# A change to a kernel

A Trainium2 kernel in raw Bass. Each change is traced through the code before it is run; then its result is given, and at the end why.

## The inputs

From the reference program:

~~~python
kernel_name = 'mk_sandwich_d4_jaxref_r8_c25b3a'
~~~

The reference program's inputs, by name, type and shape:

~~~text
L0_attn_x: float32 [1, 2048, 128]
L0_attn_ln1_w: float32 [128]
L0_attn_ln1_b: float32 [128]
L0_attn_ln2_w: float32 [128]
L0_attn_ln2_b: float32 [128]
L0_attn_time_decay: float32 [128]
L0_attn_time_first: float32 [128]
L0_attn_tmk: float32 [128]
L0_attn_tmv: float32 [128]
L0_attn_tmr: float32 [128]
L0_attn_att_kw: float32 [128, 128]
L0_attn_att_vw: float32 [128, 128]
L0_attn_att_rw: float32 [128, 128]
L0_attn_att_ow: float32 [128, 128]
L0_attn_f_tmk: float32 [128]
L0_attn_f_tmr: float32 [128]
L0_attn_f_kw: float32 [512, 128]
L0_attn_f_rw: float32 [128, 128]
L0_attn_f_vw: float32 [128, 512]
L0_ffn_Win: float32 [128, 64]
L0_ffn_bin_: float32 [64]
L0_ffn_W1: float32 [64, 16]
L0_ffn_b1: float32 [64, 16]
L0_ffn_W2: float32 [64, 16]
L0_ffn_b2: float32 [64]
L0_ffn_Wout: float32 [64, 128]
L0_ffn_bout: float32 [128]
L1_attn_wq: float32 [128, 128]
L1_attn_wk: float32 [128, 128]
L1_attn_wv: float32 [128, 128]
L1_attn_wo: float32 [128, 128]
L1_attn_wg1: float32 [128, 8]
L1_attn_wg2: float32 [8, 128]
L1_attn_norm_w: float32 [128]
L1_ffn_k0: bool [256, 512]
L1_ffn_k1: bool [512, 512]
L1_ffn_k2: bool [512, 128]
L1_ffn_s0: float32 []
L1_ffn_s1: float32 []
L1_ffn_s2: float32 []
L2_attn_in_proj_weight: float32 [3072, 128]
L2_attn_in_proj_bias: float32 [3072]
L2_attn_out_proj_weight: float32 [128, 1024]
L2_attn_out_proj_bias: float32 [128]
L2_ffn_router_w: float32 [64, 128]
L2_ffn_e_bias: float32 [64]
L2_ffn_Wg: float32 [64, 128, 64]
L2_ffn_Wu: float32 [64, 128, 64]
L2_ffn_Wd: float32 [64, 64, 128]
L2_ffn_SWg: float32 [128, 128]
L2_ffn_SWu: float32 [128, 128]
L2_ffn_SWd: float32 [128, 128]
L3_attn_in_proj_w: float32 [512, 128]
L3_attn_conv_w: float32 [256, 1, 4]
L3_attn_conv_b: float32 [256]
L3_attn_x_proj_w: float32 [32, 256]
L3_attn_dt_proj_w: float32 [256, 256]
L3_attn_dt_proj_b: float32 [256]
L3_attn_A_log: float32 [256, 16]
L3_attn_D_param: float32 [256]
L3_attn_out_proj_w: float32 [128, 256]
L3_ffn_gate_w: float32 [16, 128]
L3_ffn_gate_bias: float32 [16]
L3_ffn_w1: float32 [16, 64, 128]
L3_ffn_w2: float32 [16, 128, 64]
L3_ffn_w3: float32 [16, 64, 128]
L3_ffn_ws1: float32 [64, 128]
L3_ffn_ws2: float32 [128, 64]
L3_ffn_ws3: float32 [64, 128]
~~~

## The kernel

This version passes the check below. Parts that the changes do not touch are left out, as marked.

~~~python
from contextlib import ExitStack, contextmanager
import concourse.bass as bass
import numpy as np
from concourse import mybir
P = 128
T = 2048
N = 512
CHUNKS = T // N
TILES = N // P
PAD = 4
LEAD = 3
F32 = mybir.dt.float32
F32R = mybir.dt.float32r
BF16 = mybir.dt.bfloat16
U8 = mybir.dt.uint8
ALU = mybir.AluOpType
ACT = mybir.ActivationFunctionType
AX_X = mybir.AxisListType.X
LAYERS = 8
NORMS = ["pre0", "ln1", "ln2", "post5", "pre6", "post6", "pre7", "post7"]
NORM = {name: i for i, name in enumerate(NORMS)}
ACT_SQUARES = ["ln2", "rms", "post2", "post3", "post4", "post5", "post6", "post7"]
POOL_SQUARES = ["pre0", "ln1", "pre3", "pre4", "pre5", "pre6", "pre7"]
CENTRED = (1, 2, 3, 4, 6)
ROOTS = [("post", 0, 0), ("pre", 1, 0), ("post", 0, 1), ("pre", 1, 1), ("post", 0, 2), ("post", 1, 0),
         ("pre", 1, 2), ("pre", 2, 0), ("post", 0, 3), ("pre", 1, 3), ("post", 1, 1), ("pre", 2, 1),
         ("post", 1, 2), ("pre", 2, 2), ("post", 1, 3), ("pre", 2, 3)]
FRONT_ROOTS = len(ROOTS)
ROOTS += [("rms", 2, 0), ("post", 2, 0), ("rms", 2, 1), ("rms", 2, 2), ("pre", 3, 0), ("post", 2, 1), ("post", 2, 2),
          ("pre", 3, 1), ("rms", 2, 3), ("pre", 3, 2), ("post", 2, 3), ("pre", 3, 3)]
SETTLED = len(ROOTS)
ROOTS += [("post", 3, 0), ("pre", 4, 0), ("post", 3, 1), ("post", 4, 0), ("pre", 4, 1), ("pre", 5, 0), ("post", 3, 2),
          ("post", 4, 1), ("pre", 4, 2), ("pre", 5, 1), ("post", 3, 3), ("post", 4, 2), ("pre", 4, 3), ("pre", 5, 2),
          ("post", 4, 3), ("pre", 5, 3)]
CENTRES = [(2, 0), (2, 1), (2, 2), (2, 3), (3, 0), (3, 1), (4, 0), (3, 2), (4, 1), (3, 3), (4, 2), (4, 3)]
SQUARED = [("rms", 0), ("post2", 0), ("rms", 1), ("rms", 2), ("post2", 1), ("post2", 2), ("rms", 3), ("post2", 3),
           ("post3", 0), ("post3", 1), ("post4", 0), ("post3", 2), ("post4", 1), ("post3", 3), ("post4", 2), ("post4", 3)]
ADDED = [(2, 0), (2, 1), (2, 2), (2, 3), (3, 0), (3, 1), (4, 0), (3, 2), (4, 1), (3, 3), (4, 2), (4, 3)]
HIDDEN = [(3, 0), (3, 1), (3, 2), (3, 3), (4, 0), (4, 1), (5, 0), (4, 2), (5, 1), (4, 3), (5, 2), (5, 3)]
CENTRE_BANKS = (1, 2, 1, 3) + (1, 3) * 4
COMB_BANK = 2
TURNS = [(0, c) for c in range(CHUNKS)] + [(r, c) for half in ((0, 1), (2, 3)) for r in range(1, 5) for c in half]
TURNS += [(5, c) for c in range(CHUNKS)]
SLOTS = (1, 0, 2, 3, 1, 0)
TURNS7 = [(r, c) for half in ((0, 1), (2, 3)) for r in range(9) for c in half]
FIRST7 = 33
TURN7 = 4 * FIRST7
LAST7 = [TURNS7.index((8, c)) for c in range(CHUNKS)]
HALF_LOADED = (None, "row_loaded0", "row_loaded1", "row_loaded2", "row_loaded3")
TURN_BANKS = (2, 3, 6, 7)
ROWS_BEFORE = (512, 512, 64, 64)
ROOTS5 = [("post", 0), ("post", 1), ("post", 2), ("pre", 0), ("post", 3), ("pre", 1), ("pre", 2), ("pre", 3)]
SETUP = {name: i + 1 for order in (("bias_bank", "nam_wc_bank", "nam_bias_bank", "wo_bank", "wg_bank", "mo_bank"),
                                   ("bias_ready", "nam_wc", "nam_bias", "mo_ready"),
                                   ("zeroed", "rest_ready", "decay_negated", "nam_setup", "wo_read", "setup2",
                                    "f_setup")) for i, name in enumerate(order)}
FR_BANKS = (0, 1, 2, 5)
FK_BANKS = (4, 3)
FV_BANK, NAM_S_BANK, CENTRE_BANK = 0, 1, 7
ROOT_BANKS = (5, 6)
NAM_BANKS = (2, 3, 4, 0)
Q_BANKS = (7, 1)
BIG = 1e30
C_BANK = 5
DA_BANKS = (2, 3, 6)
# ... lines 66 to 72 stand in the diff
    [("kw", 128), ("vw", 128), ("rw", 128), ("ow", 128), ("frw", 128), ("fkw", 512), ("fvw", 512),
     ("vec", 12)],
    [("win", 128), ("wout", 128), ("w1", 8), ("b1", 8), ("w2", 8), ("bin", 1), ("b2", 1), ("bout", 1)],
    [("wq", 128), ("wk", 128), ("wv", 1024), ("wg1", 8), ("wg2", 128), ("wo", 128), ("norm_w", 1),
     ("head_sum", 1024), ("head_mean", 128)],
    [("s", 3)],
    [("wv", 1024), ("wo", 1024), ("bv", 8), ("bo", 1)],
    [("router", 64), ("bias", 64), ("before", 64)],
    [("wx", 256), ("conv", 8), ("wz", 256), ("wbc", 192), ("wdt", 512), ("wout", 256),
     ("conv_b", 2), ("dt_b", 2), ("a_log", 32), ("d", 2)],
    [("router", 16), ("bias", 16), ("before", 64)],
]
AT = []
for _cols in LAYOUT:
    _at, _o = {}, 0
    for _name, _w in _cols:
        _at[_name] = (_o, _o + _w)
        _o += _w
    AT.append(_at)
WIDTH = [sum(w for _, w in cols) for cols in LAYOUT]
PAIR = 3 * 128
DERIVED = 1024
ARENA = [4 * 1024, 4 * 1024]
def cols(c, off=0, n=N):
    return bass.ds(c * N + off, n) if not isinstance(c, int) else slice(c * N + off, c * N + off + n)
class Chain:
    def __init__(self, eng, sem):
        self.eng, self.sem, self.n, self.reg = eng, sem, 0, 0
    def __call__(self, ins):
        ins.then_inc(self.sem, 1)
        self.n += 1
    def wait(self, but=0):
        self.eng.wait_ge(self.sem, self.reg + (self.n - but))
    @contextmanager
    def each(self, count, per):
        start, reg = self.n, self.reg
        with self.eng.Fori(0, count) as i:
            self.reg = reg + i * per
            yield i
        assert self.n - start == per, (self.n - start, per)
        self.reg = reg
        self.n = start + count * per
def x_at(layer):
    return CHUNKS * (layer - 2) if layer else 0
def h_at(layer):
    return CHUNKS * (layer - 2) if layer else 0
def x_count(layer, c):
    return CHUNKS + ADDED.index((layer, c)) + 1
def h_count(layer, c):
    if 3 <= layer <= 5:
        return CHUNKS + HIDDEN.index((layer, c)) + 1
    return h_at(layer) + c + 1
def centred_count(layer, c):
# ... lines 126 to 156 left out
def sandwich(nc, x, out, weights, bools, moe0, moe1, consts, selectors, rope):
    ctx = ExitStack()
    with ctx:
        def sb(name, shape, dt=F32):
            return ctx.enter_context(nc.sbuf_tensor(name, shape, dt))
        names = """w_loaded bools_loaded tables_loaded consts_loaded x_loaded pair_loaded0 pair_loaded1
# ... lines 163 to 172 left out
            za_ready dt_bank dt_ready dl_ready du_ready bc_bank bc_step dt_clipped bcp_ready b_copied
            cb_bank da_ready db_ready hs_done hc_ready hc_pool c_loaded0 c_loaded1 sum_done carry_saved x_parts dut_bank x_bank
            x_hi_ready x_split gu_hi_ready gu_split d_hi_ready d_split hh_ready hl_ready sc_copied qr_ready
            a1_split a2_split yg_ready sum_ready back_ready setup_bank setup_read setup_done c_read comb_in
# ... lines 177 to 198 left out
        ps = ctx.enter_context(nc.psum_tensor("ps", [P, 8, N], F32))
        ident, centring, averaging = (const[:, i * 128:(i + 1) * 128] for i in range(3))
        sel_bc = sel
        def W(layer, name, a=0, b=None):
            lo, hi = AT[layer][name]
            return arena[layer % 2][:, lo + a:(hi if b is None else lo + b)]
# ... lines 205 to 208 left out
        def turned(a, n_experts):
            per_bank = N // n_experts
            at = (a % per_bank) * n_experts
            return ps[:, 4 + a // per_bank, at:at + n_experts]
# ... lines 213 to 267 left out
        w7_hi = [parts[:, home, at * PAIR:(at + 1) * PAIR] for home, at in split7]
        w7_lo = [parts[:, home, (at + 1) * PAIR:(at + 2) * PAIR] for home, at in split7]
# ... lines 270 to 296 left out
        def decays(step, i):
            return inflow(step)[:, i, :] if step in BY_PE else flow_bank(step, i)
        def flow(step, i):
            return flow_bank(step, i) if step in BY_PE else inflow(step)[:, i, :]
# ... lines 301 to 304 left out
        def du_turned(c, a, i):
            at = c % 2 * 1024 + a * 2 * P + i * P
            return g[:, 8, at:at + P]
        def b_diag(step):
            use = BY_PE.index(step) % 2
# ... lines 310 to 317 left out
        def c_copy(step):
            k = BY_POOL.index(step) % 2
            return sq[:, k * N:(k + 1) * N]
        def by_pool(step):
            return sum(k <= step for k in BY_POOL)
        def by_dve(step):
            return step + 1 - by_pool(step)
        def by_pe(step):
            return sum(k <= step for k in BY_PE)
# ... lines 327 to 330 left out
        def diag_parts(step):
            return 3 + 5 * (step // 16) + BY_PE.index(step) % 3 + 1
        block = ctx.enter_context(nc.Block())
        @block.sync
        def _(sp):
# ... lines 336 to 341 left out
            for layer in range(LAYERS):
# ... lines 343 to 348 left out
                if layer == 5:
                    sp.wait_ge(s["setup_done"], SETUP["f_setup"])
# ... lines 351 to 364 left out
                if layer == 4:
                    sp.dma_start(sel[:, :, :], selectors[:, 0:32, :]).then_inc(s["tables_loaded"], 16)
                if layer == 2:
                    sp.dma_start(g[:, 10:12, 0:T], rope[:, :, :]).then_inc(s["tables_loaded"], 16)
                if layer == 6:
# ... lines 370 to 372 left out
                    def load_c(k):
                        step = BY_POOL[k]
# ... lines 375 to 380 left out
                    for step in range(STEPS):
# ... lines 382 to 388 left out
                        if step not in BY_PE:
# ... lines 390 to 394 left out
                        if step - 6 in BY_POOL[:-2]:
                            load_c(by_pool(step - 6) + 1)
                if layer == 7:
# ... lines 398 to 402 left out
                    for half in range(2):
# ... lines 404 to 407 left out
                        for r in range(1, 9):
# ... lines 409 to 413 left out
                            if use == 3:
                                sp.wait_ge(s["hs_done"], 2 * STEPS)
                            for j in range(2):
                                row = 64 + 2 * (r - 1) + j
                                sp.dma_start(coef7[use % 4][64 * j:64 * j + 64, :],
                                             coef_dram[row:row + 1, 2 * half * N:2 * (half + 1) * N]
# ... lines 420 to 423 left out
                if layer == 5:
# ... lines 425 to 439 left out
                    def load_half(r, half):
                        for j in range(2):
                            row = 2 * (r - 1) + j
                            sp.dma_start(coef_half(r)[64 * j:64 * j + 64, :],
                                         coef_dram[row:row + 1, 2 * half * N:2 * (half + 1) * N].to_broadcast([64, 2 * N]))\
# ... lines 445 to 483 left out
        def _(pe):
            def mm(o, lhsT, rhs, start=True, stop=True, **kw):
                return nc.tensor.matmul(o, lhsT, rhs, start=start, stop=stop, **kw)
            def centre(base, src, bank, ready="y_ready"):
                for c in range(CHUNKS):
                    pe.wait_ge(s[ready], base + c + 1)
                    mm(ps[:, bank + c, :], centring, src(c)).then_inc(s["centred"], 1)
# ... lines 491 to 521 left out
            mm(ps[:, 7, 1:2], W(0, "rw"), W(0, "vec", 1, 2)).then_inc(s["setup_bank"], 1)
            pe.wait_ge(s["w_loaded"], 32)
            mm(ps[:, 7, 256:257], W(1, "wout")[0:64], W(1, "b2")[0:64]).then_inc(s["setup_bank"], 1)
# ... lines 525 to 534 left out
            pe.wait_ge(s["setup_done"], SETUP["rest_ready"])
            pe.wait_ge(s["mixed_ready"], 1)
            k_of(0)
            for c in range(CHUNKS):
# ... lines 539 to 541 left out
                if c == CHUNKS - 1:
                    pe.wait_ge(s["setup_read"], SETUP["bias_ready"])
                    pe.wait_ge(s["setup_read"], SETUP["nam_wc"])
# ... lines 545 to 551 left out
            def ln2_centre(c):
                pe.wait_ge(s["x1_ready"], c + 1)
                mm(ps[:, 4 + c, :], centring, G(5, c)).then_inc(s["centred"], 1)
# ... lines 555 to 590 left out
            def centre0(c):
# ... lines 592 to 594 left out
                mm(ps[:, CENTRE_BANK, :], centring, y[:, cols(c)]).then_inc(s["centred"], 1)
# ... lines 596 to 601 left out
            def nam_s(c):
                pe.wait_ge(s["h_of1"], c + 1)
                if c == 0:
                    pe.wait_ge(s["setup_read"], SETUP["nam_bias"])
# ... lines 606 to 608 left out
            def nam(c, first, end):
                if c == 0:
                    pe.wait_ge(s["setup_done"], SETUP["nam_setup"])
                if c == 1:
                    pe.wait_ge(s["relu_ready"], 4 * CHUNKS)
                if c == 3 and first == 0:
                    pe.wait_ge(s["fv_used"], CHUNKS)
                    pe.wait_ge(s["setup_done"], SETUP["setup2"])
# ... lines 617 to 637 left out
            def weights_of_2():
                pe.wait_ge(s["fv_used"], CHUNKS)
                mm(ps[:, NAM_BANKS[3], 0:128], W(2, "wo"), centring)
                nc.tensor.transpose(ps[0:8, NAM_BANKS[3], 128:256], W(2, "wg1"), ident).then_inc(s["setup_bank"], 1)
            def weights_of_gate():
                pe.wait_ge(s["setup_done"], SETUP["wo_read"])
                mm(ps[:, NAM_BANKS[3], 256:384], wg1_t[0:8], W(2, "wg2")[0:8]).then_inc(s["setup_bank"], 1)
# ... lines 645 to 654 left out
            mm(ps[:, NAM_S_BANK, 0:1], centring, nam_bias_of).then_inc(s["setup_bank"], 1)
# ... lines 656 to 790 left out
            def comb_centred():
                pe.wait_ge(s["comb_ready"], 1)
                mm(ps[:, COMB_BANK, 256:384], comb_t, centring)
                mm(ps[:, COMB_BANK, 384:385], centring, comb_sum).then_inc(s["comb_bank"], 1)
# ... lines 795 to 895 left out
            def experts(layer, n_experts, pairs, order, r0):
                pe.wait_ge(s["x_ready"], x_at(layer) + CHUNKS)
                pe.wait_ge(s["x_split"], CHUNKS * (order + 2))
                def product(o, slot, at, hi, lo, start=True, stop=True):
                    hi_w, lo_w = w_hi[slot][:, at:at + 128], w_lo[slot][:, at:at + 128]
# ... lines 901 to 924 left out
                def coef_turn(half):
# ... lines 926 to 928 left out
                    for c in (2 * half, 2 * half + 1):
                        for a in range(TILES):
                            at = (c * TILES + a) * n_experts
                            last = nc.tensor.transpose(ps[0:n_experts, TURN_BANKS[c], a * P:(a + 1) * P],
                                                       y[:, at:at + n_experts], ident)
# ... lines 934 to 959 left out
                    for k in (0, 1):
                        round_of(2 * i + (2 * begun + r0 + 2 + k), 1 - k, (k,))
                round_of(r0 + pairs, 1, (0,), True)
                down_product(4 * (r0 + pairs) + 1, 1, 1, False, True)
                centre5(0)
                down_product(4 * (r0 + pairs) + 2, 2, 1, False, True)
                centre5(1)
                down_product(4 * (r0 + pairs) + 3, 3, 1, False, True)
                var5("post", 0)
                centre5(2)
                var5("post", 1)
                centre5(3)
            def centre5(c):
                pe.wait_ge(s["y_ready"], y_before(5) + c + 1)
                mm(ps[:, c, :], centring, y[:, cols(c)]).then_inc(s["centred"], 1)
            def var5(kind, c):
                if kind == "post":
                    pe.wait_ge(s["sq_act"], CHUNKS * ACT_SQUARES.index("post5") + c + 1)
                else:
                    pe.wait_ge(s["sq_pool"], CHUNKS * POOL_SQUARES.index("pre6") + c + 1)
                    pe.wait_ge(s["rstd_ready"], root5_count("post", c))
                mm(ps[:, 4 + c, :], averaging, sq[:, cols(c)]).then_inc(s["var_ready"], 1)
            def xs(c):
                h(6, c)
                for i in range(2):
                    mm(ps[:, 4 * i + c, :], W(6, "wx", i * 128, i * 128 + 128), H(c)).then_inc(s["in_bank"], 1)
            experts(5, 64, 32, 0, 0)
            pe.wait_ge(s["w_loaded"], 7 * 16)
            var5("post", 2)
            var5("pre", 0)
            var5("post", 3)
            var5("pre", 1)
            xs(0)
            var5("pre", 2)
            xs(1)
            var5("pre", 3)
            xs(2)
            xs(3)
            for c in range(CHUNKS):
                pe.wait_ge(s["xs_ready"], 2 * c + 2)
                for i in range(2):
                    mm(ps[:, 4 * i + c, :], W(6, "wz", i * 128, i * 128 + 128), H(c)).then_inc(s["in_bank"], 1)
            for c in range(CHUNKS):
                pe.wait_ge(s["za_ready"], 4 * c + 4)
                for k in range(2):
                    last = mm(ps[0:96, c, :], W(6, "wbc", k * 96, k * 96 + 96), G(k, c), k == 0, k == 1)
                last.then_inc(s["bc_bank"], 1)
                for i in (1, 0):
                    if i == 0:
                        pe.wait_ge(s["b_copied"], c + 1)
                    for k in range(2):
                        last = mm(ps[:, 4 * i + c, :],
# ... lines 1012 to 1024 stand in the diff
                        at = 256 + (c * TILES + a) * 16
                        last = mm(ps[:, 0, at:at + 16], bc_whole[:, c * N + a * P:c * N + (a + 1) * P], ident[0:96, 0:16])
                last.then_inc(s["dut_bank"], 1)
            def du_into(bank, c, half):
                for a in (2 * half, 2 * half + 1):
                    for i in range(2):
                        at = (a % 2 * 2 + i) * P
# ... lines 1032 to 1037 stand in the diff
                    pe.wait_ge(s["x_ready"], x_at(7) + c - 1)
                if half:
                    pe.wait_ge(s["x_parts"], turned_parts(c, 1))
                du_into(4, c, half)
            def inflow_by_pe(step):
                c = step // 16
                pe.wait_ge(s["x_parts"], diag_parts(step))
                for i in range(2):
                    pe.wait_ge(s["hs_done"], 2 * step + i - 2)
                    for a in range(TILES):
                        last = mm(flow(step, i)[:, a * P:(a + 1) * P], du_turned(c, a, i),
                                  b_diag(step)[:, a * P:(a + 1) * P])
                    last.then_inc(s["x_bank"], 1)
            def spread_c(step):
                if step % 16 == 0:
                    pe.wait_ge(s["bcp_ready"], step // 16 + 1)
                if step:
                    pe.wait_ge(s["hc_ready"], by_dve(step) - 1)
                mm(ps[:, C_BANK, :], row(step % 16 + 16), bc_rows[:, cols(step // 16)]).then_inc(s["cb_bank"], 1)
            def sum_n(step):
                if step % 16 == 0:
                    at_least(pe, s["yg_ready"], step // 16)
                if step % 16 in D_STEPS:
                    i = D_STEPS.index(step % 16)
                    mm(ps[:, i, :], diag_d[:, i, :], G(i, step // 16), False, False, skip_group_check=True)
                if step in BY_POOL:
                    pe.wait_ge(s["hc_pool"], by_pool(step))
                else:
                    pe.wait_ge(s["hc_ready"], by_dve(step))
                for i in range(2):
                    last = mm(ps[:, i, :], ident, with_c(step)[:, i, :], step % 16 == 0, step % 16 == 15,
# ... lines 1069 to 1078 stand in the diff
                if c:
                    pe.wait_ge(s["x_ready"], x_at(7) + c)
                if c < 3:
                    pe.wait_ge(s["x_parts"], turned_parts(min(c + 1, 3), 2))
                for k in range(2):
                    last = mm(centred7(c), wout_centred[:, k * 128:k * 128 + 128], G(2 + k, c), k == 0, k == 1)
                last.then_inc(s["centred"], 1)
            def post6_var(c):
                pe.wait_ge(s["sq_act"], post6_count(ACT_SQUARES.index("post6"), c))
                if 0 < c < 3:
                    pe.wait_ge(s["sc_clipped"], 2 + c)
                mm(variance7(c), averaging, squares7).then_inc(s["var_ready"], 1)
            def pre7_var(c):
                pe.wait_ge(s["sq_act"], pre7_count(ACT_SQUARES.index("post6"), c))
                mm(variance7(c), averaging, squares7).then_inc(s["var_ready"], 1)
            def router7(c):
                h(7, c)
                for a in range(TILES):
                    last = mm(variance7(c)[:, 16 * a:16 * a + 16], normed[:, c * N + a * P:c * N + (a + 1) * P],
                              W(7, "router"))
                last.then_inc(s["sc_bank"], 1)
            def coef_turned7(c):
                bank = ps[:, c, :]
                pe.wait_ge(s["coef_ready"], 3 + c // 2)
                if c < 2:
                    pe.wait_ge(s["yg_ready"], CHUNKS)
                else:
                    pe.wait_ge(s["sc_clipped"], 6)
                for a in range(TILES):
                    at = (c % 2 * TILES + a) * 16
                    last = nc.tensor.transpose(bank[0:16, a * P:(a + 1) * P], coef_out7(c // 2)[:, at:at + 16], ident)
                last.then_inc(s["ct_bank"], 1)
            pe.wait_ge(s["w_loaded"], 16 * LAYERS)
            for step in range(STEPS):
                c, n = step // 16 - 1, step % 16
                if step + 1 in BY_PE:
                    inflow_by_pe(step + 1)
                if step - 3 in BY_POOL:
                    sum_n(step - 3)
                if step >= 2 and step - 2 not in BY_POOL:
# ... lines 1119 to 1128 stand in the diff
                    if n == 13 and c < 2:
# ... lines 1130 to 1137 stand in the diff
                mm(o, hi_w, lo, False, False, skip_group_check=True)
                return mm(o, lo_w, hi, False, stop, skip_group_check=True)
            def gate_up7(n):
                r, c = TURNS7[n]
                gb, ub = (4, 5) if n % 2 == 0 else (7, 6)
                pe.wait_ge(s["gu_split"], FIRST7 + r + 1)
                pe.wait_ge(s["x_split"], CHUNKS * 2 + c + 1)
                if n == 0:
                    pe.wait_ge(s["x_ready"], x_at(7) + 3)
                    pe.wait_ge(s["hc_ready"], by_dve(STEPS - 1))
                elif n == 1:
                    pe.wait_ge(s["sc_clipped"], 5)
                    pe.wait_ge(s["hs_done"], 2 * STEPS)
                else:
                    pe.wait_ge(s["sg_ready"], TURN7 + n - 1)
                product7(ps[:, gb, :], r, 0, x7_hi[:, cols(c)], x7_lo[:, cols(c)]).then_inc(s["g_bank"], 1)
                if n >= 2:
                    pe.wait_ge(s["hid_ready"], TURN7 + n - 1)
                product7(ps[:, ub, :], r, 128, x7_hi[:, cols(c)], x7_lo[:, cols(c)]).then_inc(s["u_bank"], 1)
            def down7(n):
                r, c = TURNS7[n]
                pe.wait_ge(s["hl_ready"], TURN7 + n + 1)
                if r == 0:
                    pe.wait_ge(s["ct_ready"], CHUNKS + 2 * (c // 2 + 1))
                product7(ps[:, c, :], r, 256, hid_hi[:, cols(n % 4)], hid_lo[:, cols(n % 4)], r == 0, r == 8)\
                    .then_inc(s["e_done"], 1)
            def centre7(c):
                pe.wait_ge(s["y_ready"], y_before(7) + c + 1)
                mm(ps[:, c, :], centring, y[:, cols(c)]).then_inc(s["centred"], 1)
            def post7_var(c):
                pe.wait_ge(s["sq_act"], CHUNKS * (ACT_SQUARES.index("post6") + 2) + c + 1)
                if c == 0:
                    pe.wait_ge(s["sg_ready"], TURN7 + len(TURNS7))
                    pe.wait_ge(s["hid_ready"], TURN7 + len(TURNS7))
                mm(ps[:, 4 + c, :], averaging, sq[:, cols(c)]).then_inc(s["var_ready"], 1)
            sum_n(STEPS - 2)
            sum_n(STEPS - 1)
            gate_up7(0)
            out_of(3)
            router7(2)
            post6_var(3)
            gate_up7(1)
            pre7_var(3)
            coef_turned7(0)
            coef_turned7(1)
            router7(3)
            for n in range(2, len(TURNS7)):
                gate_up7(n)
                if n >= 3:
                    down7(n - 3)
                if n == 14:
                    coef_turned7(2)
# ... lines 1190 to 1209 left out
        def _(act):
            chain = Chain(act, s["act_chain"])
            def f(o, i, func, **kw):
                return nc.scalar.activation(o, i, func, **kw)
# ... lines 1214 to 1233 left out
            act.wait_ge(s["setup_done"], SETUP["zeroed"])
            for c in range(CHUNKS):
                act.wait_ge(s["raw_ready"], c + 1)
                f(y[:, cols(c)], ps[:, c, :], ACT.Copy).then_inc(s["y_ready"], 1)
            act.wait_ge(s["w_loaded"], 16)
            f(small[:, 15:16], W(0, "vec", 10, 11), ACT.Exp).then_inc(s["decay_ready"], 1)
            act.wait_ge(s["setup_done"], SETUP["rest_ready"])
            for w, k in (("kw", 4), ("vw", 5), ("rw", 6)):
                f(now_w[w], W(0, w), ACT.Copy, scale=W(0, "vec", k, k + 1))
                last = f(last_w[w], W(0, w), ACT.Copy, scale=rest_of[w])
# ... lines 1244 to 1246 left out
            act.wait_ge(s["setup_bank"], SETUP["bias_bank"])
            f(v_bias, ps[:, 7, 0:1], ACT.Copy)
            f(r_bias, ps[:, 7, 1:2], ACT.Copy).then_inc(s["setup_read"], 1)
            act.wait_ge(s["setup_bank"], SETUP["nam_wc_bank"])
            f(nam_bias_of, ps[:, 7, 256:257], ACT.Identity, bias=W(1, "bout")).then_inc(s["setup_read"], 1)
            act.wait_ge(s["setup_done"], SETUP["decay_negated"])
# ... lines 1253 to 1316 left out
            def copy_k(c):
                act.wait_ge(s["k_bank2"], c + 1)
                f(G(0, c), ps[:, NAM_BANKS[c], :], ACT.Copy).then_inc(s["k2_ready"], 1)
# ... lines 1320 to 1344 left out
            act.wait_ge(s["setup_bank"], SETUP["nam_bias_bank"])
            f(nam_bout, ps[:, NAM_S_BANK, 0:1], ACT.Copy).then_inc(s["setup_read"], 1)
# ... lines 1347 to 1425 left out
            def input_hi(layer, c):
                act.wait_ge(s["h_ready"], h_count(layer, c))
                f(x_hi[:, cols(c)], H(c), ACT.Copy).then_inc(s["x_hi_ready"], 1)
# ... lines 1429 to 1442 left out
            def signs1():
                act.wait_ge(s["setup_done"], SETUP["f_setup"])
# ... lines 1445 to 1450 left out
            def signs0():
                f(sign0, tmp[:, 0:512], ACT.Copy, scale=sign_of[:, 0:1]).then_inc(s["signed"], 1)
# ... lines 1453 to 1457 left out
            def comb_turned():
                act.wait_ge(s["comb_bank"], 1)
                f(comb_t, ps[:, COMB_BANK, 0:128], ACT.Copy)
                f(comb_sum, ps[:, COMB_BANK, 128:129], ACT.Identity, bias=W(4, "bo")).then_inc(s["comb_ready"], 1)
            def comb_copied():
                act.wait_ge(s["comb_bank"], 2)
                f(comb, ps[:, COMB_BANK, 256:384], ACT.Copy)
                f(comb_bias, ps[:, COMB_BANK, 384:385], ACT.Copy).then_inc(s["comb_ready"], 1)
            def gate_up_hi(r, slot, loaded):
                act.wait_ge(s[f"pair_loaded{slot}"], loaded)
                at_least(act, s["u_bank"], 4 * r - 4)
                f(w_hi[slot][:, 0:256], pair_w[slot][:, 0:256], ACT.Copy).then_inc(s["gu_hi_ready"], 1)
            def down_hi(r, slot):
                at_least(act, s["e_done"], 4 * r - 4)
                f(w_hi[slot][:, 256:384], pair_w[slot][:, 256:384], ACT.Copy).then_inc(s["d_hi_ready"], 1)
            def gate_up_hi_early(r, used):
# ... lines 1474 to 1478 left out
                f(w_hi[SLOTS[r]][:, 0:256], pair_w[k][:, 0:256], ACT.Copy).then_inc(s["gu_hi_ready"], 1)
            def down_hi_early(r, used):
                at_least(act, s["e_done"], used)
                f(w_hi[SLOTS[r]][:, 256:384], pair_w[1 - r % 2][:, 256:384], ACT.Copy).then_inc(s["d_hi_ready"], 1)
# ... lines 1483 to 1489 left out
            for k in range(3, 8 * CHUNKS, 4):
# ... lines 1491 to 1493 left out
                f(v_copy(k), ps[:, v_bank(k), :], ACT.Copy).then_inc(s["v_copied"], 1)
# ... lines 1495 to 1591 left out
            def experts(layer, n_experts, pairs, order, r0):
# ... lines 1593 to 1598 left out
                def hidden_hi(n, c):
                    act.wait_ge(s["hid_ready"], n + 1)
                    at_least(act, s["e_done"], n - 3)
                    f(hid_hi[:, cols(c)], g[:, 6, (c % 2) * N:(c % 2 + 1) * N], ACT.Copy).then_inc(s["hh_ready"], 1)
# ... lines 1603 to 1611 left out
                def coef_copied(c, bank):
                    act.wait_ge(s["ct_bank"], CHUNKS * order + c + 1)
                    f(coef_rows[0:n_experts, cols(c)], ps[0:n_experts, bank, :], ACT.Copy).then_inc(s["ct_ready"], 1)
# ... lines 1615 to 1654 left out
            def y_copy5(c):
                act.wait_ge(s["e_done"], CHUNKS * 32 + c + 1)
                f(y[:, cols(c)], ps[:, c, :], ACT.Copy).then_inc(s["y_ready"], 1)
# ... lines 1658 to 1672 left out
            y_copy5(3)
            square5(2)
            root5("post", 1)
            square5(3)
            root5("post", 2)
            root5("pre", 0)
            root5("post", 3)
            root5("pre", 1)
            act.wait_ge(s["w_loaded"], 7 * 16)
            act.wait_ge(s["a_ready"], 1)
            f(neg_a, W(6, "a_log"), ACT.Exp).then_inc(s["a_ready"], 1)
            def xs_copied(c):
                for i in range(2):
                    act.wait_ge(s["in_bank"], 2 * c + i + 1)
                    f(g[:, 8 + i, cols(c, LEAD)], ps[:, 4 * i + c, :], ACT.Copy).then_inc(s["xs_ready"], 1)
            xs_copied(0)
            root5("pre", 2)
            xs_copied(1)
            root5("pre", 3)
            xs_copied(2)
            xs_copied(3)
            def bc_copied(c):
                act.wait_ge(s["bc_bank"], c + 1)
                f(bc_whole[:, cols(c)], ps[0:96, c, :], ACT.Copy).then_inc(s["b_copied"], 1)
            for c in range(CHUNKS):
                for i in range(2):
                    act.wait_ge(s["in_bank"], 2 * CHUNKS + 2 * c + i + 1)
                    f(G(2 + i, c), ps[:, 4 * i + c, :], ACT.Silu).then_inc(s["za_ready"], 1)
                if c >= 2:
                    bc_copied(c - 2)
                for i in range(2):
                    act.wait_ge(s["conv_ready"], 2 * c + i + 1)
                    f(G(i, c), G(4 + i, c), ACT.Silu, bias=W(6, "conv_b", i, i + 1)).then_inc(s["za_ready"], 1)
            use_log_exp()
            for c in range(CHUNKS):
                if c < 2:
                    bc_copied(2 + c)
                for i in (1, 0):
                    act.wait_ge(s["dt_clipped"], 2 * c + 2 - i)
                    chain(f(G(8 + i, c), G(8 + i, c), ACT.Exp))
                    chain.wait()
                    f(G(8 + i, c), G(8 + i, c), ACT.Ln, bias=one).then_inc(s["dt_ready"], 1)
            act.wait_ge(s["dl_ready"], 2 * CHUNKS)
            act.wait_ge(s["a_ready"], 3)
            def state_step(step):
                c, n = step // 16, step % 16
                for i in range(2):
                    if step in BY_PE:
                        act.wait_ge(s["hs_done"], 2 * step - 6)
                    elif 2 * step + i >= 3:
                        act.wait_ge(s["hs_done"], 2 * step + i - 2)
                    f(decays(step, i), G(4 + i, c), ACT.Exp,
                      scale=neg_a[:, n + 16 * i:n + 16 * i + 1]).then_inc(s["da_ready"], 1)
# ... lines 1726 to 1732 stand in the diff
                    act.wait_ge(s["x_bank"], 2 * (by_pe(step) - 2))
                for a in range(TILES):
                    at = (step // 16 * TILES + a) * 16 + step % 16
                    last = f(b_diag(step)[:, a * P:(a + 1) * P], ident, ACT.Copy, scale=b_by_token[:, at:at + 1])
                last.then_inc(s["x_parts"], 1)
            def save_carry(step):
                n = step % 16
                act.wait_ge(s["hs_done"], 2 * step + 2)
                f(carried[:, :, n:n + 1], states(step % 4)[:, :, N - 1:N], ACT.Copy).then_inc(s["carry_saved"], 1)
            def post6_square(c):
                act.wait_ge(s["centred"], CHUNKS * 7 + c + 1)
                f(squares7, centred7(c), ACT.Square).then_inc(s["sq_act"], 1)
            def post6_root(c):
                act.wait_ge(s["var_ready"], post6_count(NORM["post6"], c))
                if c:
                    act.wait_ge(s["rstd_ready"], pre7_count(NORM["post6"], c - 1))
                chain(f(roots7, variance7(c), ACT.Ln, bias=eps5))
                chain.wait()
                f(roots7, roots7, ACT.Exp, scale=-0.5).then_inc(s["rstd_ready"], 1)
            def pre7_square(c):
                act.wait_ge(s["x_ready"], x_at(7) + c + 1)
                f(squares7, resid[:, cols(c)], ACT.Square).then_inc(s["sq_act"], 1)
            def pre7_root(c):
                act.wait_ge(s["var_ready"], pre7_count(NORM["post6"], c))
                chain(f(roots7, variance7(c), ACT.Ln, bias=eps5))
                chain.wait()
                f(variance7(c), roots7, ACT.Exp, scale=-0.5).then_inc(s["rstd_ready"], 1)
            def input7_hi(c):
                act.wait_ge(s["h_ready"], h_count(7, c))
                act.wait_ge(s["sum_done"], 16 * c + 16)
                f(x7_hi[:, cols(c)], H(c), ACT.Copy).then_inc(s["x_hi_ready"], 1)
            def sigmoid7(half):
                both = score7[:, half * 128:(half + 1) * 128]
                act.wait_ge(s["sc_clipped"], 2 * half + 4)
                chain(f(both, both, ACT.Exp, scale=-1.0))
                chain.wait()
                chain(f(both, both, ACT.Ln, bias=one))
                chain.wait()
                f(both, both, ACT.Exp, scale=-1.0).then_inc(s["sc_copied"], 1)
            def coef_copied7(c):
                act.wait_ge(s["ct_bank"], CHUNKS + c + 1)
                f(coef_rows7[:, cols(c)], ps[0:16, c, :], ACT.Copy).then_inc(s["ct_ready"], 1)
            def weights7_hi(r):
                if r < 4:
                    act.wait_ge(s["pair_loaded0"], 272)
                elif r < 8:
                    act.wait_ge(s["pair_loaded1"], 288)
                else:
                    act.wait_ge(s["pair_loaded0"], 288)
                    act.wait_ge(s["gu_split"], FIRST7 + 4)
                if r == 0:
                    act.wait_ge(s["db_ready"], of_rows(47))
                f(w7_hi[r], staged[r], ACT.Copy).then_inc(s["gu_hi_ready"], 1)
            def silu(n):
                act.wait_ge(s["g_bank"], TURN7 + n + 1)
                if n >= 2:
                    act.wait_ge(s["hid_ready"], TURN7 + n - 1)
                else:
                    act.wait_ge(s["db_ready"], len(B_ROWS))
                f(silu7(n), ps[:, 4 if n % 2 == 0 else 7, :], ACT.Silu).then_inc(s["sg_ready"], 1)
            def hidden_hi(n):
                act.wait_ge(s["hid_ready"], TURN7 + n + 1)
                if n >= 4:
                    act.wait_ge(s["e_done"], TURN7 + n - 3)
                else:
                    act.wait_ge(s["hs_done"], 2 * STEPS)
                f(hid_hi[:, cols(n % 4)], hidden7(n), ACT.Copy).then_inc(s["hh_ready"], 1)
            def y_copy(c):
                act.wait_ge(s["e_done"], TURN7 + LAST7[c] + 1)
                f(y[:, cols(c)], ps[:, c, :], ACT.Copy).then_inc(s["y_ready"], 1)
            def post7_square(c):
                act.wait_ge(s["centred"], CHUNKS * 8 + c + 1)
                f(sq[:, cols(c)], ps[:, c, :], ACT.Square).then_inc(s["sq_act"], 1)
            def post7_root(c):
                act.wait_ge(s["var_ready"], NORM["post7"] * CHUNKS + c + 1)
                chain(f(rstd[:, cols(c)], ps[:, 4 + c, :], ACT.Ln, bias=eps5))
                chain.wait()
                f(rstd[:, cols(c)], rstd[:, cols(c)], ACT.Exp, scale=-0.5).then_inc(s["rstd_ready"], 1)
            for step in range(STEPS):
                c, n = step // 16 - 1, step % 16
                state_step(step)
                if step == 1:
                    act.wait_ge(s["dut_bank"], 1)
                    f(b_by_token, ps[:, 0, 256:512], ACT.Copy).then_inc(s["x_parts"], 1)
                    du_copied(0, 0)
                    du_copied(0, 1)
                    act.wait_ge(s["setup_bank"], SETUP["mo_bank"])
                    f(wout_centred, ps[:, 0, 0:256], ACT.Copy).then_inc(s["setup_read"], 1)
                if step >= 2:
                    save_carry(step - 2)
                if step + 3 in BY_PE:
                    diag_of_b(step + 3)
                if n == 13 and c < 2:
                    du_copied(c + 2, 0)
                if n == 1 and 0 <= c < 3:
                    du_copied(c + 1, 1)
                if c >= 0:
                    if n == 6:
                        post6_square(c)
                    if n == 8:
                        post6_root(c)
                    if n == 10:
                        pre7_square(c)
                    if n == 12:
                        pre7_root(c)
                    if n == 14 and c < 2:
                        input7_hi(c)
                if step == 50:
                    sigmoid7(0)
                if step == 60:
                    weights7_hi(0)
                if step == 62:
                    weights7_hi(1)
            weights7_hi(2)
            input7_hi(2)
            post6_square(3)
            post6_root(3)
            pre7_square(3)
            pre7_root(3)
            coef_copied7(0)
            coef_copied7(1)
            sigmoid7(1)
            for n in range(len(TURNS7)):
                silu(n)
                if n:
                    hidden_hi(n - 1)
                if n % 2 == 1 and n < 12:
                    weights7_hi(n // 2 + 3)
                if n == 4:
                    input7_hi(3)
                if n == 15:
                    coef_copied7(2)
                    coef_copied7(3)
                if n == 22:
                    y_copy(0)
                    y_copy(1)
                if n == 26:
                    post7_square(0)
                    post7_square(1)
            hidden_hi(35)
            use_log_exp()
            y_copy(2)
            post7_root(0)
# ... lines 1876 to 1881 left out
            for c in range(CHUNKS):
                act.wait_ge(s["raw_ready"], CHUNKS + c + 1)
                f(tmp[:, cols(c)], ps[:, 4 + c, :], ACT.Copy).then_inc(s["back_ready"], 1)
        @block.gpsimd
        def _(pool):
# ... lines 1887 to 1912 left out
            def rotate_q(c):
                pool.wait_ge(s["tables_loaded"], 16)
# ... lines 1915 to 2001 left out
            for layer in range(2, LAYERS):
# ... lines 2003 to 2051 left out
                if layer == 6:
# ... lines 2053 to 2078 left out
                    def b_times_du(step):
                        if step % 16 == 0:
                            pool.wait_ge(s["du_ready"], step // 16 + 1)
                        if step == 2:
                            pool.wait_ge(s["dl_ready"], 2 * CHUNKS)
# ... lines 2084 to 2101 left out
                    for step in range(STEPS):
                        if step in BY_POOL:
# ... lines 2104 to 2122 left out
        def _(dve):
# ... lines 2124 to 2172 left out
            def running_max(c):
# ... lines 2174 to 2176 left out
                else:
                    dve.wait_ge(s["setup_done"], SETUP["decay_negated"])
                v.tensor_tensor_scan(G(8, c, 1), w_decay.to_broadcast([P, N]), ps[:, c, :],
                                     g[:, 8, cols(c, 0, 1)], ALU.add, ALU.max).then_inc(s["pp_ready"], 1)
            def average(c):
                dve.wait_ge(s["eb_ready"], c + 1)
                dve.wait_ge(s["v_bank"], c + 1)
                dve.wait_ge(s["setup_read"], SETUP["bias_ready"])
# ... lines 2185 to 2221 left out
            chain(v.tensor_reduce(nam_row_mean, W(1, "wout"), AX_X, ALU.add))
# ... lines 2223 to 2225 left out
            chain(v.tensor_scalar(nam_wout_centred, W(1, "wout"), nam_row_mean, None, ALU.subtract))
# ... lines 2227 to 2283 left out
            def rotate_k(c):
                dve.wait_ge(s["tables_loaded"], 16)
# ... lines 2286 to 2329 left out
            dve.wait_ge(s["setup_bank"], SETUP["wo_bank"])
# ... lines 2331 to 2337 left out
            dve.wait_ge(s["setup_bank"], SETUP["wg_bank"])
# ... lines 2339 to 2408 left out
            def lo_of(home, bank, k, done):
                at = slice(k * N, (k + 1) * N)
                v.scalar_tensor_tensor(home[1][:, at], bank, 0.0, home[0][:, at].bitcast(F32),
# ... lines 2412 to 2589 left out
            def glu_early(n):
                r, c = TURNS[n]
                half, at = c // 2, c % 2 * N
                loaded = (HALF_LOADED[r], 32 * (half + 1)) if c % 2 == 0 else None
                glu(n, n % 2, coef_half(r)[:, at:at + N], loaded)
# ... lines 2595 to 2711 left out
            def deltas(c):
                for i in (1, 0):
                    dve.wait_ge(s["dt_ready"], 2 * c + 2 - i)
                    v.scalar_tensor_tensor(G(4 + i, c), ps[:, 4 * i + c, :], W(6, "dt_b", i, i + 1), G(8 + i, c),
                                           ALU.add, ALU.max).then_inc(s["dl_ready"], 1)
            def delta_times_x(c):
                dve.wait_ge(s["dl_ready"], 2 * c + 2)
                tt(g[:, 6:8, cols(c)], g[:, 4:6, cols(c)], g[:, 0:2, cols(c)]).then_inc(s["du_ready"], 1)
# ... lines 2720 to 2729 left out
            def scan(step):
                n = step % 16
                if step not in BY_PE:
                    dve.wait_ge(s["db_ready"], of_rows(step))
                if step >= 4:
                    dve.wait_ge(s["carry_saved"], step - 3)
                    if step - 4 in BY_POOL:
                        dve.wait_ge(s["hc_pool"], by_pool(step - 4))
                for i in range(2):
                    dve.wait_ge(s["da_ready"], 2 * step + i + 1)
                    if step in BY_PE:
# ... lines 2741 to 2779 left out
            for k in range(STEPS):
# ... lines 2781 to 2792 left out
                if k + 1 < STEPS:
                    scan(k + 1)
                if k not in BY_POOL:
# ... lines 2796 to 2822 left out
def kernel(**inputs):
# ... lines 2824 to 2853 left out
    packed = [
# ... lines 2855 to 2859 left out
        dict(win=_np.concatenate([L(1, "Win")] * 2, 1), wout=twice(L(1, "Wout")), w1=halves(L(1, "W1")),
# ... lines 2861 to 2871 left out
        dict(wx=L(6, "in_proj_w")[:256].T, conv=tiled(L(6, "conv_w")[:, 0, :]),
             wz=L(6, "in_proj_w")[256:].T,
             wbc=tiled(_np.concatenate([L(6, "x_proj_w").T] * 3, 1)),
             wdt=tiled(L(6, "dt_proj_w").T), wout=L(6, "out_proj_w"), conv_b=col(L(6, "conv_b")),
# ... lines 2876 to 2886 left out
        E, Hn, I = gate.shape
# ... lines 2888 to 2924 left out
~~~

## The check

Each version is built for the chip and then run in the instruction-level simulator with its race detector on. The run must end, and the outputs must be finite and agree with the reference within bounds. A version can fail by a data race, a semaphore race, a deadlock, NaN or inf, wrong values, a read of memory that it has not written, or a refusal by the build. The simulator fills memory that was never written with NaN and refuses most reads of bytes that still belong to an earlier tile.

## Change 1, to the kernel above

~~~diff
--- before.py
+++ after.py
@@ -66,7 +66,7 @@
 STEPS = 16 * CHUNKS
 D_STEPS = (7, 11)
 BY_POOL = [s for s in range(STEPS - 1) if s % 2 == 1]
-BY_PE = [s for s in range(STEPS) if s % 16 in (6, 10, 14)]
+BY_PE = [s for s in range(STEPS) if s % 16 in (8, 10, 14)]
 B_ROWS = [s for s in range(STEPS) if s not in BY_PE]
 B_LOADED = 16 * len(B_ROWS) // 4
 LAYOUT = [
@@ -1012,13 +1012,6 @@
                                   W(6, "wdt", k * 256 + i * 128, k * 256 + i * 128 + 128), G(k, c),
                                   k == 0, k == 1)
                     last.then_inc(s["dt_bank"], 1)
-            pe.wait_ge(s["dl_ready"], 2 * CHUNKS)
-            for k in range(2):
-                last = mm(ps[:, 0, k * 128:k * 128 + 128], W(6, "wout", k * 128, k * 128 + 128), centring)
-            last.then_inc(s["setup_bank"], 1)
-            pe.wait_ge(s["tables_loaded"], 32)
-            def row(n):
-                return sel_bc[:, n, :]
             def b_turned():
                 for c in range(CHUNKS):
                     for a in range(TILES):
@@ -1032,6 +1025,18 @@
                         last = nc.tensor.transpose(ps[:, bank, at:at + P], g[:, 6 + i, c * N + a * P:c * N + (a + 1) * P],
                                                    ident)
                 last.then_inc(s["dut_bank"], 1)
+            pe.wait_ge(s["dl_ready"], 2)
+            b_turned()
+            pe.wait_ge(s["du_ready"], 1)
+            du_into(4, 0, 0)
+            du_into(1, 0, 1)
+            pe.wait_ge(s["dl_ready"], 2 * CHUNKS)
+            for k in range(2):
+                last = mm(ps[:, 0, k * 128:k * 128 + 128], W(6, "wout", k * 128, k * 128 + 128), centring)
+            last.then_inc(s["setup_bank"], 1)
+            pe.wait_ge(s["tables_loaded"], 32)
+            def row(n):
+                return sel_bc[:, n, :]
             def du_turn(c, half):
                 pe.wait_ge(s["du_ready"], c + 1)
                 if c >= 2:
@@ -1069,10 +1074,6 @@
                               skip_group_check=True)
                 last.then_inc(s["sum_done"], 1)
             spread_c(0)
-            b_turned()
-            pe.wait_ge(s["du_ready"], 1)
-            du_into(4, 0, 0)
-            du_into(7, 0, 1)
             pe.wait_ge(s["setup_read"], SETUP["mo_ready"])
             def out_of(c):
                 pe.wait_ge(s["yg_ready"], c + 1)
@@ -1119,10 +1120,12 @@
                     sum_n(step - 2)
                 if step == STEPS - 2:
                     sum_n(step - 1)
+                if step + 1 < STEPS and step + 1 not in BY_POOL:
+                    spread_c(step + 1)
                 if c >= 0 and step < STEPS:
                     if n == 3:
                         out_of(c)
-                    if n == 6:
+                    if n == 7:
                         post6_var(c)
                     if n == 10:
                         pre7_var(c)
@@ -1130,8 +1133,6 @@
                         router7(c)
                 if c < 2 and n in (11, 15):
                     du_turn(c + 2, n // 15)
-                if step + 1 < STEPS and step + 1 not in BY_POOL:
-                    spread_c(step + 1)
             def product7(o, r, at, hi, lo, start=True, stop=True):
                 hi_w, lo_w = w7_hi[r][:, at:at + 128], w7_lo[r][:, at:at + 128]
                 mm(o, hi_w, hi, start, False, skip_group_check=True)
@@ -1726,7 +1727,7 @@
             def du_copied(c, half):
                 act.wait_ge(s["dut_bank"], 2 * c + half + 2)
                 at = c % 2 * 1024 + half * N
-                f(g[:, 8, at:at + N], ps[:, 7 if (c, half) == (0, 1) else 4, :], ACT.Copy).then_inc(s["x_parts"], 1)
+                f(g[:, 8, at:at + N], ps[:, 1 if (c, half) == (0, 1) else 4, :], ACT.Copy).then_inc(s["x_parts"], 1)
             def diag_of_b(step):
                 act.wait_ge(s["x_parts"], 1)
                 if by_pe(step) > 2:
@@ -1812,11 +1813,11 @@
                 c, n = step // 16 - 1, step % 16
                 state_step(step)
                 if step == 1:
+                    act.wait_ge(s["setup_bank"], SETUP["mo_bank"])
                     act.wait_ge(s["dut_bank"], 1)
                     f(b_by_token, ps[:, 0, 256:512], ACT.Copy).then_inc(s["x_parts"], 1)
                     du_copied(0, 0)
                     du_copied(0, 1)
-                    act.wait_ge(s["setup_bank"], SETUP["mo_bank"])
                     f(wout_centred, ps[:, 0, 0:256], ACT.Copy).then_inc(s["setup_read"], 1)
                 if step >= 2:
                     save_carry(step - 2)
~~~

### Trace

1. Hunks in order.
 - BY_PE residues go from 6,10,14 to 8,10,14. This touches B_ROWS, the b_diag slots, inflow slots, flow banks and x_parts.
 - The `wout` product (bank 0 columns 0:256, setup_bank) and `row` move down.
 - `b_turned` (bank 0 columns 256:512) and two `du_into` calls move up behind dl_ready 2 and du_ready 1. The second half goes to bank 1, formerly 7.
 - The old calls after `spread_c(0)` go.
 - `spread_c(step + 1)` moves ahead of the per-chunk work, and post6_var goes from n 6 to n 7.
 - `du_copied` reads bank 1 for (0,1).
 - The mo_bank wait precedes the copy of b_by_token.

2. Do the counts survive the new BY_PE? It still has 12 entries, so B_ROWS stays 52 and B_LOADED 208. All entries are even, hence disjoint from BY_POOL. x_parts reaches 3 at ACT step 1. Diagonals for 8, 10, 14 come at steps 5, 7, 11, giving 4, 5, 6, while `diag_parts` gives 3+0+(0,1,2)+1. Step 13 gives 7 and step 17 gives 8. Step 24's diagonal comes at 21 as the ninth: 3+5+0+1 = 9. Chunk 3: 45 gives 17, 49 gives 18, step 56 wants 19. Agreed.

3. Does the shorter gap 8 to 10 reuse a buffer early? b_diag alternates by index: 8 uses 0, 10 uses 1, 14 uses 0. For 14, `2 * (by_pe(step) - 2)` is 2, both of step 8's inflow increments. For 24 it is 4, covering step 10. `act.wait_ge(s["hs_done"], 2 * step - 6)` covers scans through step-4, and the flow bank wait is 2*step+i-2; neither is tied to residue 6. The slot maps and the pool's guards are left out.

4. Bank 0. `b_turned` follows dl_ready 2, so both deltas of chunk 0 (banks 4 and 0) are finished. Its source bc_whole has all four copies, because the dt loop ended with `pe.wait_ge(s["b_copied"], c + 1)` at 4. The later `wout` product starts a group in the same bank; the Trainium skill says such a start clears bits, not data, so columns 256:512 survive. Could ACT read bank 0 while that product writes it? ACT now waits mo_bank before reading b_by_token, which closes the collision the reordering would have opened.

5. Bank 4, first half: deltas(0) with i=1 read it, and dl_ready 2 covers that. The source g[:,6:8] of chunk 0 is covered by du_ready 1.

6. Bank 1, second half. The dt product for c=1, i=0 sits there, read by `ps[:, 4 * i + c, :]` in deltas(1), which raises dl_ready to 4. PE waits only for dl_ready 2 and du_ready 1. Does du_ready 1 imply deltas(1)? It does if DVE issues deltas(1) before delta_times_x(0); otherwise PE overwrites an unread bank, a race. The calling order is in lines 2720 to 2729, left out. The pool waits dl_ready 8 separately at step 2, so du_ready 1 probably comes before all deltas, though that does not place deltas(1). Running one chunk behind would suit the wait in `delta_times_x`. This remains open.

7. Later uses of bank 1: sum_n(0) writes it only after `pe.wait_ge(s["setup_read"], SETUP["mo_ready"])`, which ACT raises after both du copies on its FIFO queue. dut_bank stays 1, 2, 3.

8. Does ACT at step 1 wait for something PE cannot send? mo_bank needs dl_ready 8, already met by ACT's own wait. PE then does spread_c(0) and waits for mo_ready. ACT state_step(1) needs hs_done 1, which is scan(0), fed by pool and ACT. No cycle appears.

9. Can the moved spread block post6_var? At n=7 PE first does inflow for 8, needing hs_done 2*8+1-2 = 15 (relative to the chunk), scan 7's first half, then spread for 8, needing hc through 6. ACT state_step(7) supplies scan 7, before ACT's post6_root at n=8. In the old code ACT reached that root only after state_step(8), itself needing scan 7's first half, so a DVE wait for the root could not precede scan 7. At n=3, spread for 4 needs hc of 2, independent of out_of. ACT's post6_square at n=6 uses only out_of. It closes.

10. The last steps: STEPS-1 spreads nothing, as the guard excludes step 64; sum_n calls are unchanged. At n=10 and router7 no spread precedes, since step+1 is odd.

11. The riskiest access is the bank 1 write. It is held by du_ready 1 only if the unprinted DVE order puts deltas(1) first. Bank choice and the matching mo_bank move fit such an order, and no printed line contradicts it. The forecast leans to a pass, with a data race on bank 1 as the main alternative.

Verdict before the run: it passes the check (chance of passing: 62 in 100).

### Result

The version passed the check. It also gave the right result on a Trainium2 chip.

## Why change 1 passed

A near version failed with a data race:

~~~text
PsumBankConflict: PSUM bank conflict (core 0): Activation READ(ps) and the earlier PE WRITE(ps) both use PSUM bank 0, partitions 0-31, and nothing orders them: the earlier instruction is PE instruction #1811 and engine Activation is only synchronized with PE instructions through #1801.
Prior Instruction I-2056 :  PE Matmult out=[dt.float32@ps_set+128:[[4096, 128], [1, 128]]] in=[dt.float32@const_set+128:[[384, 128], [1, 128]], dt.float32@arena0_set+1352:[[4096, 128], [1, 128]]] start_tensor_calc=True stop_tensor_calc=True tile_size=(128, 128) tile_position=(0, 0)  update:S[setup_bank]++1
[cut]
~~~

From that version to this one:

~~~diff
--- before.py
+++ after.py
@@ -1814,9 +1814,9 @@
                 state_step(step)
                 if step == 1:
+                    act.wait_ge(s["setup_bank"], SETUP["mo_bank"])
                     act.wait_ge(s["dut_bank"], 1)
                     f(b_by_token, ps[:, 0, 256:512], ACT.Copy).then_inc(s["x_parts"], 1)
                     du_copied(0, 0)
                     du_copied(0, 1)
-                    act.wait_ge(s["setup_bank"], SETUP["mo_bank"])
                     f(wout_centred, ps[:, 0, 0:256], ACT.Copy).then_inc(s["setup_read"], 1)
                 if step >= 2:
~~~

The weak place is PSUM bank 0 at ACT's step 1. Change 1 puts `b_turned()` before the `wout` product on PE. `b_turned` fills columns 256:512 and raises dut_bank to 1; the product later writes columns 0:256 of the same bank and raises setup_bank.

With only `act.wait_ge(s["dut_bank"], 1)` in front of the `b_by_token` copy, ACT may read the bank while that product is still writing. The near version did this. Its message names PE's Matmult into ps with `update:S[setup_bank]++1`, PE instruction #1811, and says ACT was synchronized only through #1801. The message does not print the ACT instruction; it is likely the copy of `ps[:, 0, 256:512]`. The gap of ten fits the eight transposes of two `du_into` calls plus the two product matmuls.

The passing version waits `act.wait_ge(s["setup_bank"], SETUP["mo_bank"])` first, so both writers are finished. The starting kernel ran the product before `b_turned`; the Trainium skill's PSUM and TensorE pages say matmuls complete in program order, so dut_bank covered it there.

The rule comes from the skill and the message: two engines must be ordered per bank and quadrant, and disjoint columns do not help.

The trace in hindsight. The forecast was right. Step 4 decided it: it asked whether ACT could read bank 0 while the product writes it and closed that with the moved mo_bank wait, the very line the near version has later. Step 10 is false about `router7`: the kernel prints `if n == 13 and c < 2:` above that call, so step + 1 is even there and `spread_c(step + 1)` does precede it; the clean run shows that this did no harm. Step 6 left bank 1 open, since the order of `deltas(1)` and `delta_times_x(0)` lies in left-out lines; the clean run settles that the race detector found the early write ordered, without showing which line orders it. Step 3 left slot maps and pool guards to unprinted lines. Step 8's finding of no cycle is confirmed by the run ending.

To carry over. When a PE write to a PSUM bank and quadrant is moved behind the increment that a reader on another engine waits for, check that the reader now also waits for that write, or that the write waits for the reader, even where the columns are disjoint.
